# A change to a kernel

A Trainium2 kernel in raw Bass. Each change is traced through the code before it is run; then its result is given, and at the end why.

## The inputs

From the reference program:

~~~python
kernel_name = 'mk_decoder_postln_d1_seqx_r4_2cb7d6'
~~~

The reference program's inputs, by name, type and shape:

~~~text
x: float32 [2, 512, 512]
ctx_2048: float32 [2, 1024, 512]
L0_attn_wq_codes: float32 [512, 2048]
L0_attn_wq_scales: float32 [16, 2048]
L0_attn_bq: float32 [2048]
L0_attn_wk_codes: float32 [512, 2048]
L0_attn_wk_scales: float32 [16, 2048]
L0_attn_bk: float32 [2048]
L0_attn_wv_codes: float32 [512, 2048]
L0_attn_wv_scales: float32 [16, 2048]
L0_attn_bv: float32 [2048]
L0_attn_wo_codes: float32 [2048, 512]
L0_attn_wo_scales: float32 [64, 512]
L0_attn_bo: float32 [512]
L0_xattn_W_qkv: float32 [1536, 512]
L0_xattn_W_o: float32 [512, 512]
L0_xattn_beta_q: float32 []
L0_xattn_beta_k: float32 []
L0_xattn_gate: float32 []
L0_xattn_log_tau: float32 []
L0_ffn_w_gate_up: float32 [4096, 512]
L0_ffn_w_down: float32 [512, 2048]
~~~

## The kernel

This version passes the check below. Parts that the changes do not touch are left out, as marked.

~~~python
from contextlib import ExitStack, nullcontext
import concourse.bass as bass
from concourse import mybir
F32 = mybir.dt.float32
F32R = mybir.dt.float32r
BF16 = mybir.dt.bfloat16
I32 = mybir.dt.int32
ALU = mybir.AluOpType
ACT = mybir.ActivationFunctionType
AX = mybir.AxisListType.X
NB, S, D = 2, 512, 512
NH, HD = 16, 128
# ... lines 13 to 18 left out
NJ = 32
HB = [(2 * p + i, b) for p in range(6) for b in range(2) for i in range(2)]
HB += [(12 + i, b) for b in range(2) for i in range(4)]
WJ = []
for _j, (_h, _b) in enumerate(HB):
    WJ.append(WJ[_j - 2] if _j >= 2 and HB[_j - 2][0] == _h else _j)
AVEND = {(_h // 4, _b): _j for _j, (_h, _b) in enumerate(HB)}
# ... lines 26 to 28 left out
    def up(self, key=0):
        self.n += self.step
        self.value[key] = self.n
        return self.sem, self.step
    def at(self, key=0):
        return self.sem, self.value[key] if self.known else 0
    def settle(self):
        self.n, self.known = 0, True
class Chain:
    def __init__(self, sem, keys):
        self.sem, self.value = sem, {key: n + 1 for n, key in enumerate(keys)}
    def up(self, key):
        return self.sem, 1
    def at(self, key):
        return self.sem, self.value[key]
    def before(self, key):
        return self.sem, self.value[key] - 1
# ... lines 46 to 48 left out
    def wait_ge(self, sem, value):
        if self.reached.get(id(sem), 0) < value:
            self.reached[id(sem)] = value
            self.engine.wait_ge(sem, value)
# ... lines 53 to 60 left out
class Search:
    def __init__(self):
        self.ready, self.done, self.live = set(), set(), {0: [0, 0], 1: [1, 0]}
        self.order = self._order()
    def _order(self):
        made = []
        while self.live:
            for z in sorted(self.live):
                n, s = self.live[z]
# ... lines 70 to 72 left out
                self.live[z][1] += 1
                if s == 15:
                    self.done.add(n)
                    self.live[z] = [n + 2, 0]
                    if n + 2 > 7:
                        del self.live[z]
                    continue
                yield made
                made = []
# ... lines 82 to 87 stand in the diff
            out += next(self.order, [])
        return out
def o_tile(i):
    j, qt = divmod(i, 4)
    return (j // 2 - 1, 2 * (j % 2) + qt - 2) if qt >= 2 and j >= 2 else None
def v_tile(i):
    j, qt = divmod(i, 4)
    u = j % 8
# ... lines 96 to 104 left out
def pieces_at(i):
# ... lines 106 to 109 left out
    if qt in (1, 2) and j + 3 < NJ and WJ[j + 3] == j + 3:
# ... lines 111 to 114 left out
LASTPIECE = [piece for i in range(4 * NJ) for piece in pieces_at(i)][-1]
# ... lines 116 to 119 left out
def low_plan():
    queue = [(-1, ("v", 0, kt)) for kt in range(4)]
    looks, early, late, col, seen, full = {}, {}, {}, {}, {}, []
    for i in range(-1, 4 * NJ):
# ... lines 124 to 145 left out
def ring_plan():
# ... lines 147 to 152 left out
    for i in range(4 * NJ):
        j, qt = divmod(i, 4)
        if qt < 2 and j + 1 < NJ:
            take("qk", j + 1, qt)
        if qt == 0 and j > 0:
            take("av", j - 1)
        if o_tile(i):
            for h in range(2):
                take("o", *o_tile(i), h)
        if v_tile(i):
            take("v", *v_tile(i))
        for key in SUMS_EARLY.get(i, []) + SUMS_LATE.get(i, []):
            take("sum", key)
        if i == 4:
            take("factor")
        if i == 114:
            take("borow")
        if j == 30 and qt in (1, 2):
            take("x2t", 2 * qt - 2)
            take("x2t", 2 * qt - 1)
        if i in (123, 124):
            take("qx", 2 * (i - 123))
            take("qx", 2 * (i - 123) + 1)
        if i in (125, 126):
            take("xs", i - 125, 0)
            take("xs", i - 125, 1)
    take("av", NJ - 1)
    for tt in range(4):
        for h in range(2):
            take("o", NJ // 2 - 1, tt, h)
    return bank
BANK = ring_plan()
def row_writers(r):
    b, tt = divmod(r, 4)
    qs = [2 * p + b for p in range(6)]
    out = ["bo1"] + [(q, h) for q in qs for h in range(2)]
    if b == 0 and tt < 2:
        out += [(12, 0), (12, 1), (13, 0), (13, 1), "bo2"]
    elif b == 0:
        out += [(12, 0), (12, 1), "bo2", (13, 0), (13, 1)]
    else:
# ... lines 194 to 200 stand in the diff
        P = [top.enter_context(nc.psum_tensor(f"p{i}", [128, 512], F32)) for i in range(8)]
        def sbt(ctx, name, shape, dt=F32):
            return ctx.enter_context(nc.sbuf_tensor(name, shape, dt))
        acc = sbt(top, "acc", [128, 8, 512])
        ident = sbt(top, "ident", [128, 128])
        bqk_t = sbt(top, "bqk_t", [128, 32])
        nms = sbt(top, "nms", [128, 4])
        rs = sbt(top, "rs", [128, 8])
# ... lines 209 to 241 left out
        CB = sbt(ph1, "CB", [128, 512])
        BO = sbt(ph1, "BO", [128, 512])
# ... lines 244 to 267 left out
        OBUF = SX0[:, :].rearrange("p (s c) -> p s c", s=2)
        ONE = SX0[:, :].rearrange("p (s c) -> p s c", s=2)
        bv_f = mv[:, :, :].rearrange("p a b -> p (a b)")
        sr = SX0[:, 0:512].rearrange("p (w c) -> p w c", w=2)
        sx_ = SX0[:, 512:1024].rearrange("p (w c) -> p w c", w=2)
        tiny = st6[:, 0:3, :].rearrange("p a (b c) -> p (a b) c", c=2)
        tinyi = st6[:, 3:6, :].bitcast(I32).rearrange("p a (b c) -> p (a b) c", c=2)
        ref, dif, neq, cm, tmp, cc, rc = (tiny[:, i] for i in range(7))
        mski, k1 = tinyi[:, 0], tinyi[:, 1, 0:1]
# ... lines 277 to 282 stand in the diff
        def hh(n):
            return CN2[:, 0] if n == 2 * NM - 1 else HH[:, n % 2]
        def cols(t, width=128):
            return slice(t * width, (t + 1) * width)
        def quad(ap):
            return ap.rearrange("p (a c) -> p a c", a=4)
        def halves_of(piece):
            kind, n, a = piece
# ... lines 291 to 320 left out
        oproj, oscl = sig("oproj"), sig("oscl")
        rows = [Chain(top.enter_context(nc.semaphore(f"s_row{r}")), row_writers(r)) for r in range(8)]
        bias_sum, borowp, borow = sig("bias_sum"), sig("borowp"), sig("borow")
# ... lines 324 to 343 left out
        def released(q, tt, h):
            return (oscl, (q, tt)) if scaled_by_act(q, tt, h) else (rows[4 * HB[2 * q][1] + tt], (q, h))
        def o_added(n):
            q, tt = divmod(n, 4)
            return rows[4 * HB[2 * q][1] + tt].at((q, 1))
        def sync(e, w):
# ... lines 350 to 362 left out
            def load_piece(piece):
                kind, n, a = piece
                before = in_slot[len(slot) % 4]
# ... lines 366 to 368 left out
                elif kind == "o":
                    k = load_raw(piece, wo[n])
                    ssrc = so[4 * n:4 * n + 4, :].unsqueeze(1).to_broadcast((4, 32, 512))
                else:
                    h = HB[n][0]
# ... lines 374 to 377 left out
                w.wait_ge(*low_done(before).at(before))
# ... lines 379 to 381 left out
            for kt in range(4):
                e.dma_start(acc[:, kt], xT[0][:, cols(kt, 512)]).then_inc(*x_in[kt].up())
            slot["qk", 0, 1], in_slot[1] = 1, ("qk", 0, 1)
            e.dma_start(bqk_t[:, :], bqk).then_inc(*bqk_in.up())
            e.dma_start(CB[:, :], sv[:, 0:512].unsqueeze(1).to_broadcast((16, 8, 512))).then_inc(*sv0_in.up())
            for kt in range(2):
                load_raw(("v", 0, kt), wv[0, kt])
            for a, src, ss in ((0, wq, sq), (1, wk, sk)):
                e.dma_start(ONE[:, a], src[1]).then_inc(*one_in[2 * a].up())
                e.dma_start(BO[:, cols(a)], blocks8(ss, 1)).then_inc(*one_in[2 * a + 1].up())
# ... lines 392 to 395 left out
            for kt in range(4):
                e.dma_start(acc[:, 4 + kt], xT[1][:, cols(kt, 512)]).then_inc(*x_in[4 + kt].up())
            for i in range(4 * NJ):
# ... lines 399 to 412 left out
                if i == 3:
                    for b in range(2):
                        w.wait_ge(*x_hi.at((b, 3)))
                        w.wait_ge(*x_lo.at((b, 3)))
                        e.dma_start(acc[:, 4 * b:4 * b + 4, :], xn[:, 4 * b:4 * b + 4, :]).then_inc(*acc_in[b].up())
                if i == 0:
                    w.wait_ge(*w_hi.at(("qk", 1, 1)))
                    w.wait_ge(*w_lo_p.at(("qk", 1, 1)))
                    e.dma_start(BO[:, :], bo.to_broadcast((128, 512))).then_inc(*bo_in.up())
# ... lines 422 to 458 left out
            for n in range(2, 2 * NM + 1):
# ... lines 460 to 469 left out
                if n == NM:
                    for r in range(4):
                        w.wait_ge(*rows[r].at("ln3"))
                        e.dma_start(out[r], acc[:, r]).then_inc(*stored.up(r))
            for r in range(4, 8):
                w.wait_ge(*rows[r].at("ln3"))
                e.dma_start(out[r], acc[:, r]).then_inc(*stored.up(r))
            w.wait_ge(*stored.at(7))
        def tensor(e, w):
            regs = {n: e.alloc_register("lo_" + n) for n in ("qk", "v", "o")}
            held = {}
            def claim(k, by, key):
# ... lines 482 to 484 left out
                return P[k]
# ... lines 486 to 491 left out
            for _ in range(WARM):
                e.matmul(P[7][:, 0:128], one, one, start=True, stop=True)
            for a in range(2):
                ps = claim(BANK["qk", 0, a], qk_lo, (0, a))
# ... lines 496 to 504 left out
            v_bank = [2, 3, 4, BANK["v", 0, 0, 3]]
            def v_first(kt):
                for tt in range(4):
                    if kt == 0:
                        claim(v_bank[tt], v_lo, (0, 0, tt))
                    ps, c = P[v_bank[tt]][:, :], cols(tt)
# ... lines 511 to 532 left out
            def proj_qk(j, a):
                b, s, piece = HB[j][1], j % 2, ("qk", WJ[j], a)
                wh, wl, xh, xl = WQK[:, s, a, 0], WQK[:, s, a, 1], XT[:, b, 0], XT[:, b, 1]
                branch = HB[j][0] >= 2
# ... lines 537 to 540 left out
                ps = claim(BANK["qk", j, a], qk_lo, (j, a))[:, :]
# ... lines 542 to 554 left out
            def proj_v(g, b, tt):
# ... lines 556 to 561 left out
                ps = claim(BANK["v", g, b, tt], v_lo, (g, b, tt))[:, :]
# ... lines 563 to 577 left out
            def attend(j):
                h, b = HB[j]
# ... lines 580 to 582 left out
                ps = claim(BANK["av", j], ot_lo, j)[:, :]
# ... lines 584 to 590 left out
            def proj_o(q, tt):
                p, c = HB[2 * q][0] // 2, cols(tt)
                if tt == 0:
                    load_flag("o", ("o", p))
                for h in range(2):
# ... lines 596 to 598 left out
                    ps = claim(BANK["o", q, tt, h], *released(q, tt, h))[:, :]
# ... lines 600 to 604 left out
            def add_lows(key):
                n, c = low_size(key), LOWCOL[key] % 4
                w.wait_ge(*low_abs.at(LOWPIECES[key][-1]))
                ps = claim(BANK["sum", key], low_flag, key)
                e.matmul(ps[0:1, 0:n], ones[:, 0:1], mag[:, c, 0:n], start=True, stop=True).then_inc(*low_sum.up(key))
            def row_T(r, ps, by):
                for kt in range(4):
                    m = e.transpose(ps[:, cols(kt)], acc[:, r, cols(kt)], ident[:, :])
                m.then_inc(*by.up(r))
            def q_proj(b, m, k, half=None):
# ... lines 615 to 619 left out
                ps = (claim(k, qx_hi if b else qx_lo_d, (b, m)) if h0 == 0 else P[k])[:, q]
# ... lines 621 to 640 left out
            for i in range(4 * NJ):
                j, qt = divmod(i, 4)
                if qt < 2 and j + 1 < NJ:
# ... lines 644 to 648 left out
                if o_tile(i):
                    proj_o(*o_tile(i))
# ... lines 651 to 653 left out
                    add_lows(key)
                if qt < 3:
                    transposed(i)
                if i + 2 < 4 * NJ:
                    scores(i + 2)
                for key in SUMS_LATE.get(i, []):
                    add_lows(key)
                if i == 4:
                    ps = claim(BANK["factor",], factor_d, "neq")
                    w.wait_ge(*factor_d.at(("dif", 1)))
                    e.matmul(ps[:, 0:2], one, dif, start=True, stop=True).then_inc(*factorp.up())
                if i == 114:
                    ps = claim(BANK["borow",], borow, 0)
                    w.wait_ge(*bias_sum.at(NH - 1))
                    e.matmul(ps[:, :], one, CB[:, :], start=True, stop=True).then_inc(*borowp.up())
                if j == 30 and qt in (1, 2):
                    for r in (2 * qt - 2, 2 * qt - 1):
                        ps = claim(BANK["x2t", r], x2_lo_d, r)
                        w.wait_ge(*rows[r].at("ln1"))
                        row_T(r, ps, x2p)
                if i in (123, 124):
                    for m in (2 * (i - 123), 2 * (i - 123) + 1):
                        q_proj(0, m, BANK["qx", m])
                if i in (125, 126):
                    for hf in range(2):
                        x_scores(i - 125, hf, BANK["xs", i - 125, hf])
            x_scores(2, 0, 0)
            attend(NJ - 1)
            x_scores(2, 1, 1)
            for tt in range(4):
                proj_o(NJ // 2 - 1, tt)
            x_scores(3, 0, 0)
            def x2_T(r):
                ps = claim(r, x2_hi, r)
                w.wait_ge(*rows[r].at("ln1"))
# ... lines 689 to 709 left out
            def x_values(n, ms, banks, q):
# ... lines 711 to 714 left out
                for m, k in zip(ms, banks):
# ... lines 716 to 718 left out
                    ps, c = P[k][:, q], cols(m)
# ... lines 720 to 723 left out
            def x_out(r, k):
# ... lines 725 to 727 left out
                ps = claim(k, rows[r], "cross")[:, :]
# ... lines 729 to 735 left out
            def x3_T(r, k):
                ps = claim(k, x3_lo, r)
                w.wait_ge(*rows[r].at("ln2"))
                row_T(r, ps, x3p)
            def gate_up(n, banks, half=None):
# ... lines 741 to 743 left out
                for a in range(2):
# ... lines 745 to 747 left out
                    ps = (claim(k, gate if a else silu, n) if h0 == 0 else P[k])[:, c]
# ... lines 749 to 756 left out
            def down(n, tt):
# ... lines 758 to 760 left out
                if m == 0:
                    claim(tt, rows[4 * (n // NM) + tt], "ffn")
                ps, h, d = P[tt][:, :], hh(n), WD[:, n % 3]
# ... lines 764 to 832 left out
        def scalar(e, w):
# ... lines 834 to 837 left out
            def high(piece):
# ... lines 839 to 848 left out
                e.activation(halves_of(piece)[0], src, ACT.Copy).then_inc(*w_hi.up(piece))
            def x_high(b, kt):
                w.wait_ge(*x_in[4 * b + kt].at())
                e.activation(XT[:, b, 0, kt], acc[:, 4 * b + kt], ACT.Copy).then_inc(*x_hi.up((b, kt)))
            def qk_high(j, a):
                h, s = HB[j][0], j % 2
# ... lines 855 to 858 left out
                e.activation(QK[:, s, a, 0], P[BANK["qk", j, a]][:, :], ACT.Identity,
                             bias=bqk_t[:, a * 16 + h:a * 16 + h + 1]).then_inc(*qk_hi.up((j, a)))
            def v_high(g, b, tt):
                k = (2, 3, 4, 7)[tt] if (g, b) == (0, 0) else BANK["v", g, b, tt]
                w.wait_ge(*vproj.at((g, b, tt)))
                e.activation(V[:, b, 0, tt], P[k][:, :], ACT.Copy).then_inc(*v_hi.up((g, b, tt)))
            def exponential(i):
# ... lines 866 to 869 left out
                e.activation(PR[:, i % 2, :], P[i % 2][:, :], ACT.Exp, bias=nms[:, i % 4:i % 4 + 1],
                             scale=ssc[:, 0:1] if HB[j][0] > 1 else SC,
# ... lines 872 to 880 left out
            def low_total(key):
                c, n = LOWCOL[key], low_size(key)
                w.wait_ge(*low_sum.at(key))
                e.activation(fsum[:, 0:n], P[BANK["sum", key]][0:1, 0:n], ACT.Copy,
                             accum_out=flag[:, c:c + 1]).then_inc(*low_flag.up(key))
            def pt_high(i):
                j, qt = divmod(i, 4)
                w.wait_ge(*ptr.at(i))
                e.activation(PT[:, 0, :, cols(qt)], quad(P[2 + i % 2][:, :]), ACT.Copy).then_inc(*pt_hi.up(i))
            def ot_high(j):
                w.wait_ge(*av.at(j))
                e.activation(OT[:, j % 4, 0], P[BANK["av", j]][:, :], ACT.Copy).then_inc(*ot_hi.up(j))
            def o_scale(q, tt):
                j, n = 2 * q + 1, 4 * q + tt
                w.wait_ge(*oproj.at((q, tt, 1)))
                w.wait_ge(*recip.at(j))
                if n >= 2:
# ... lines 898 to 904 stand in the diff
                if table.n:
                    w.wait_ge(table.sem, table.n)
                e.activation(dm[:, 0:1], eps_t[:, 0:1], f).then_inc(*table.up(table.n))
            def ln_std(key, r0, n):
                for r in range(r0, r0 + n):
                    w.wait_ge(*mean.at((key, r)))
                w.wait_ge(*const.at("eps"))
                e.activation(sd[:, r0:r0 + n], mv[:, r0:r0 + n, 1], ACT.Sqrt,
                             bias=eps_t[:, 0:1]).then_inc(*std.up((key, r0)))
            def conv(key, dst):
                k = slot[key]
                w.wait_ge(*raw_in[k].at(key))
                e.activation(dst, RAW[:, k, :], ACT.Copy).then_inc(*c_hi.up(key))
# ... lines 918 to 923 left out
            def conv_ct(b, n):
                if b == 0:
                    w.wait_ge(*proj.at((31, 1)))
                elif n < 4:
                    w.wait_ge(*score.at(127))
                else:
                    w.wait_ge(*av.at(31))
                conv(("ct", b, n), CT[b][:, n // 2, 0, cols(n % 2, 512)])
            made = {"cn": 0}
            def conv_cn(k=1):
                for _ in range(k):
                    n = made["cn"]
                    if n == 32:
                        return
                    made["cn"] += 1
                    if n < 2:
                        w.wait_ge(*pt_lo.at(127))
# ... lines 941 to 947 stand in the diff
                        b = (n - 5) // 16
                        w.wait_ge(*avxp.at((n - 5, 2 * ((n - 5) // 8 % 2) + 1 if b else 3)))
                    conv(("cn", n, 0), cn(n)[:, 0])
            def conv_gu(n):
                if n < 2 * NM:
                    for a in range(2):
                        w.wait_ge(*gup.at((n - 2, 1, 1)) if n > 1 else xsp.at((3, 1)))
                        conv(("gu", n, a), WF[:, 2 * (n % 2) + a, 0])
# ... lines 956 to 961 left out
            def staged(src, dst, free, tag, key, done, taken, low):
                s = stage_n["n"] % 2
                stage_n["n"] += 1
                w.wait_ge(*done.at(key))
# ... lines 966 to 971 left out
                e.activation(quad(buf) if tag == "T" else buf, src, ACT.Copy).then_inc(*taken.up(key))
                stage_free[s] = (low, key)
                return s
            def x2_high(r, direct):
                src, dst = quad(P[BANK["x2t", r] if direct else r][:, :]), X2T[:, 0, :, cols(r % 4)]
# ... lines 977 to 979 left out
                e.activation(dst, src, ACT.Copy).then_inc(*x2_hi.up(r))
            def qx_high(b, m):
                ps = P[4 + m if b else BANK["qx", m]][:, :]
                w.wait_ge(*qxp.at((b, m, 1)))
                w.wait_ge(*av.at(AVEND[3, b]))
                if b:
# ... lines 986 to 989 left out
                    e.activation(SG[:, s, :], ps, ACT.Copy).then_inc(*qx_cp.up((b, m)))
                    stage_free[s] = (qx_lo_p, (b, m))
                e.activation(QX[:, b, 0, m], ps, ACT.Copy).then_inc(*qx_hi.up((b, m)))
            def xs_copy(n, hf, k):
# ... lines 994 to 1001 left out
                e.activation(sx(n)[:, cols(hf, 512)], P[k][:, :], ACT.Copy,
                             scale=cf[:, 7:8]).then_inc(*xs_out.up((n, hf)))
                if hf and n != 1:
                    topk.ready.add(n)
            def search(steps):
                for n, s in steps:
                    if s == 13:
                        w.wait_ge(*top8.at((n, 6)))
                        w.wait_ge(*negmax.at(n))
                        e.activation(WX[n % 2], sx(n), ACT.Exp, bias=nmx[:, n:n + 1]).then_inc(*pexp.up(n))
# ... lines 1012 to 1033 left out
            for i in range(4 * NJ):
                j, qt = divmod(i, 4)
                if qt < 2 and j + 1 < NJ:
# ... lines 1037 to 1041 left out
                if o_tile(i) and scaled_by_act(*o_tile(i), 1):
                    o_scale(*o_tile(i))
# ... lines 1044 to 1051 left out
                if i + 2 < 4 * NJ:
                    exponential(i + 2)
                for piece in LOOKS.get(i, []):
                    look(piece)
                if i:
                    for piece in pieces_at(i - 1):
                        high(piece)
                if i == 16:
                    w.wait_ge(*small_in.at("scal"))
                    e.activation(cf[:, 0:1], sc_t[:, 0:1], ACT.Exp, scale=-1.0).then_inc(*coef_a.up(0))
                    e.activation(cf[:, 1:2], sc_t[:, 1:2], ACT.Exp).then_inc(*coef_a.up(1))
                if i == 114:
                    w.wait_ge(*borowp.at())
                    w.wait_ge(*rows[7].at("bo1"))
                    e.activation(BO[:, :], P[BANK["borow",]][:, :], ACT.Copy).then_inc(*borow.up())
                if j in (28, 29) and qt >= 2:
                    conv_xw(0, 2 * (j - 28) + qt - 2)
                if (j, qt) == (29, 3):
                    ln_std(1, 0, 4)
                if j == 30 and qt in (1, 2):
                    for r in (2 * qt - 2, 2 * qt - 1):
                        x2_high(r, True)
                if 122 <= i <= 124:
                    for n in range(3 * (i - 122), min(3 * (i - 121), 8)):
                        conv_ct(0, n)
# ... lines 1077 to 1079 left out
                if i in (125, 126):
                    for hf in range(2):
                        xs_copy(i - 125, hf, BANK["xs", i - 125, hf])
                    search(topk.run(i - 124))
                if i >= 126:
                    for n in (2 * (i - 126), 2 * (i - 126) + 1):
                        conv_ct(1, n)
                if i == 127:
                    topk.ready.add(1)
                    search(topk.run(2))
            xs_copy(2, 0, 0)
            search(topk.run(1))
# ... lines 1092 to 1104 stand in the diff
            x2_high(5, False)
            xs_copy(3, 1, 1)
            search(topk.run(2))
            x2_high(6, False)
            x2_high(7, False)
            act_table(ACT.Exp)
            conv_gu(0)
            search(topk.run(4))
# ... lines 1113 to 1126 left out
            search(topk.until(1))
            def px_high(n, hf, k):
                src = quad(P[k][:, :])
# ... lines 1130 to 1133 left out
                e.activation(dst, src, ACT.Copy).then_inc(*px_hi.up((n, hf)))
            def ox_high(b, ms, banks, q, n):
                for m, k in zip(ms, banks):
                    w.wait_ge(*avxp.at((n, m)))
                    e.activation(OX[:, 0, m, q], P[k][:, q], ACT.Copy).then_inc(*ox_hi.up((b, m, q.stop)))
            def x3_high(r, k):
                w.wait_ge(*x3p.at(r))
                w.wait_ge(*xsp.at((7, 1)))
                e.activation(X3[r // 4][:, 0, :, cols(r % 4)], quad(P[k][:, :]), ACT.Copy).then_inc(*x3_hi.up(r))
            def gate_act(n, banks):
# ... lines 1144 to 1147 left out
                e.activation(HF[:, n % 2, :], P[banks[0]][:, :], ACT.Silu).then_inc(*silu.up(n))
# ... lines 1149 to 1154 left out
                e.activation(hh(n)[:, 0], HF[:, n % 2, :], ACT.Copy).then_inc(*h_hi.up(n))
# ... lines 1156 to 1163 left out
            conv_cn(3)
            for kt in range(8):
                if kt < 3:
                    conv_cn()
                if kt < 7:
                    search(topk.run(2 if kt < 2 or kt > 5 else 1))
            ox_high(0, M4, M4, LEFT, 7)
            conv_cn(2)
# ... lines 1172 to 1182 stand in the diff
            search(topk.run(2))
            ln_std(2, 0, 2)
            for n in range(3):
                conv_wd(n)
            for kt in range(8):
                if kt < 3:
                    conv_cn()
                if kt < 4:
# ... lines 1191 to 1196 left out
            ln_std(2, 2, 2)
# ... lines 1198 to 1206 left out
            def px_pair(n):
                search(topk.until(n))
                for hf in range(2):
                    px_high(n, hf, 6 + hf)
            for n in range(2, 2 * NM + 1):
                if n in (7, 12):
                    px_pair(5 if n == 7 else 7)
                if n == 14:
                    search(topk.until(4))
                    search(topk.until(5))
                    ln_std(2, 4, 2)
# ... lines 1218 to 1233 left out
                if n == 14:
                    search(topk.until(6))
                    search(topk.until(7))
                    ln_std(2, 6, 2)
# ... lines 1238 to 1243 left out
                if n == NM:
                    act_table(ACT.Sqrt)
                    ln_std(3, 0, 4)
# ... lines 1247 to 1251 left out
            def last_apply(tt):
                r = 4 + tt
                w.wait_ge(*last_bias.at(tt))
                e.activation(acc[:, r], acc[:, r], ACT.Identity, bias=nms[:, tt:tt + 1],
                             scale=rstd[:, r:r + 1]).then_inc(*rows[r].up("ln3"))
# ... lines 1257 to 1263 left out
        def vector(e, w):
            topk = Search()
            def multiply(piece):
# ... lines 1267 to 1273 left out
                else:
                    w.wait_ge(*sv0_in.at())
                    e.tensor_tensor(raw, raw, CB[:, :], ALU.mult).then_inc(*mul_d.up(piece))
# ... lines 1277 to 1283 left out
            def x_low(b, kt):
                w.wait_ge(*x_hi.at((b, kt)))
                e.tensor_tensor(XT[:, b, 1, kt], acc[:, 4 * b + kt], XT[:, b, 0, kt],
                                ALU.subtract).then_inc(*x_lo.up((b, kt)))
            def qk_low(j, a):
                h, s = HB[j][0], j % 2
                w.wait_ge(*qk_hi.at((j, a)))
                w.wait_ge(*bqk_in.at())
                e.scalar_tensor_tensor(out=QK[:, s, a, 1], in0=P[BANK["qk", j, a]][:, :],
                                       scalar=bqk_t[:, a * 16 + h:a * 16 + h + 1], in1=QK[:, s, a, 0],
                                       op0=ALU.add, op1=ALU.subtract).then_inc(*qk_lo.up((j, a)))
            def v_low(g, b, tt):
                k = (2, 3, 4, 7)[tt] if (g, b) == (0, 0) else BANK["v", g, b, tt]
                w.wait_ge(*v_hi.at((g, b, tt)))
                e.tensor_tensor(V[:, b, 1, tt], P[k][:, :], V[:, b, 0, tt], ALU.subtract).then_inc(*v_lo.up((g, b, tt)))
            def maximum(i):
# ... lines 1300 to 1302 left out
                e.tensor_scalar(JK[:, :], P[i % 2][:, :], ssc[:, 1:2] if HB[i // 4][0] > 1 else -SC, None,
                                ALU.mult, ALU.min, accum_out=nms[:, i % 4:i % 4 + 1]).then_inc(*smax.up(i))
            def reciprocals(j):
                w.wait_ge(*sexp.at(4 * j + 3))
                if j >= 4 and scaled_by_act(j // 2 - 2, 3, j % 2):
                    w.wait_ge(*oscl.at((j // 2 - 2, 3)))
                e.reciprocal(ri[:, 4 * (j % 4):4 * (j % 4) + 4],
                             rs[:, 4 * (j % 2):4 * (j % 2) + 4]).then_inc(*recip.up(j))
            def pt_low(i):
                j, qt = divmod(i, 4)
                w.wait_ge(*pt_hi.at(i))
                e.tensor_tensor(PT[:, 1, :, cols(qt)], quad(P[2 + i % 2][:, :]), PT[:, 0, :, cols(qt)],
                                ALU.subtract).then_inc(*pt_lo.up(i))
            def ot_low(j):
                w.wait_ge(*ot_hi.at(j))
                e.tensor_tensor(OT[:, j % 4, 1], P[BANK["av", j]][:, :], OT[:, j % 4, 0],
                                ALU.subtract).then_inc(*ot_lo.up(j))
            def o_add(q, tt, h):
                j, r = 2 * q + h, 4 * HB[2 * q][1] + tt
                w.wait_ge(*oproj.at((q, tt, h)))
                w.wait_ge(*recip.at(j))
                w.wait_ge(*rows[r].before((q, h)))
                e.scalar_tensor_tensor(out=acc[:, r], in0=P[BANK["o", q, tt, h]][:, :],
                                       scalar=ri[:, 4 * (j % 4) + tt:4 * (j % 4) + tt + 1], in1=acc[:, r],
                                       op0=ALU.mult, op1=ALU.add).then_inc(*rows[r].up((q, h)))
            def ln_stats(key, rs_, writer):
                for r in rs_:
                    w.wait_ge(*rows[r].at(writer))
                    e.bn_stats(st6[:, r, :], acc[:, r]).then_inc(*stats.up((key, r)))
                for r in rs_:
                    w.wait_ge(*stats.at((key, r)))
                    e.bn_aggr(mv[:, r, :], st6[:, r, :]).then_inc(*mean.up((key, r)))
            def ln_rstd(key, r0, n):
                w.wait_ge(*std.at((key, r0)))
                e.reciprocal(rstd[:, r0:r0 + n], sd[:, r0:r0 + n]).then_inc(*rstds.up((key, r0)))
            def ln_apply(key, r, r0):
                w.wait_ge(*rstds.at((key, r0)))
                e.tensor_scalar(acc[:, r], acc[:, r], mv[:, r, 0:1], rstd[:, r:r + 1],
                                ALU.subtract, ALU.mult).then_inc(*rows[r].up(f"ln{key}"))
            def search(steps):
                for n, s in steps:
                    z, src = n % 2, sx(n) if s < 2 else WX[n % 2]
                    m = m8[:, z, :]
                    if s == 0 or s < 13:
                        if s < 2:
                            w.wait_ge(*xs_out.at((n, 1)))
                            if n > 1:
                                w.wait_ge(*pmask.at(n - 2))
                            elif n:
                                w.wait_ge(*oproj.at((14, 3, 1)))
                            else:
                                w.wait_ge(*mul_p.at(LASTPIECE))
                    if s < 13 and s % 2 == 0:
                        r = s // 2
                        if r:
                            w.wait_ge(*repl.at((n, r - 1)))
                            w.wait_ge(*negmax.at(n))
                        e.max(m, src).then_inc(*top8.up((n, r)))
                        if r == 0:
                            w.wait_ge(*top8.at((n, 0)))
                            e.tensor_scalar(nmx[:, n:n + 1], m[:, 0:1], -1.0, None,
                                            ALU.mult).then_inc(*negmax.up(n))
                    elif s < 13:
                        r = s // 2
                        w.wait_ge(*top8.at((n, r)))
                        e.match_replace(WX[z], m, src, -3.0e38).then_inc(*repl.up((n, r)))
                    elif s == 14:
                        w.wait_ge(*pexp.at(n))
                        e.scalar_tensor_tensor(out=sx(n), in0=sx(n), scalar=m[:, 5:6], in1=WX[z], op0=ALU.is_ge,
                                               op1=ALU.mult, accum_out=rsx[:, n:n + 1]).then_inc(*pmask.up(n))
                    elif s == 15:
                        w.wait_ge(*pmask.at(n))
                        e.reciprocal(rix[:, n:n + 1], rsx[:, n:n + 1]).then_inc(*prec.up(n))
# ... lines 1376 to 1393 left out
            def factor(i):
# ... lines 1395 to 1408 left out
                if i == 4:
                    w.wait_ge(*factorp.at())
                    e.tensor_scalar(neq, P[BANK["factor",]][:, 0:2], 0.0, None, ALU.is_gt).then_inc(*factor_d.up("neq"))
                    w.wait_ge(*factor_d.at("neq"))
                    e.tensor_scalar(mski, neq, 8388607.0, -8388608.0, ALU.mult, ALU.add).then_inc(*factor_d.up("mask"))
# ... lines 1414 to 1418 left out
                if i == 7:
# ... lines 1420 to 1424 left out
                    e.tensor_scalar(tmp, cm, -1.0, 1.0, ALU.mult, ALU.add).then_inc(*factor_d.up("t1"))
                if i == 8:
# ... lines 1427 to 1429 left out
                    e.tensor_tensor(cc, tmp, cm, ALU.add).then_inc(*factor_d.up("cc"))
# ... lines 1431 to 1442 left out
            def coefficients():
                w.wait_ge(*coef_a.at(0))
                e.tensor_scalar(cf[:, 2:3], cf[:, 0:1], 1.0, None, ALU.add).then_inc(*coef_d.up("a"))
# ... lines 1446 to 1448 left out
                e.tensor_scalar(cf[:, 4:5], cf[:, 3:4], -1.0, 1.0, ALU.mult, ALU.add).then_inc(*coef_d.up("c"))
                e.tensor_scalar(cf[:, 5:6], cf[:, 3:4], sc_t[:, 2:3], None, ALU.mult).then_inc(*coef_d.up("d"))
                w.wait_ge(*coef_d.at("d"))
                e.scalar_tensor_tensor(out=cf[:, 6:7], in0=cf[:, 4:5], scalar=sc_t[:, 3:4], in1=cf[:, 5:6],
                                       op0=ALU.mult, op1=ALU.add).then_inc(*coef_d.up("e"))
# ... lines 1454 to 1457 left out
            def x2_low(r):
                w.wait_ge(*x2_hi.at(r))
                c = cols(r % 4)
                e.tensor_tensor(X2T[:, 1, :, c], quad(P[BANK["x2t", r]][:, :]), X2T[:, 0, :, c],
                                ALU.subtract).then_inc(*x2_lo_d.up(r))
            def qx_low(m):
                w.wait_ge(*qx_hi.at((0, m)))
                e.tensor_tensor(QX[:, 0, 1, m], P[BANK["qx", m]][:, :], QX[:, 0, 0, m],
                                ALU.subtract).then_inc(*qx_lo_d.up((0, m)))
            def value_bias(piece):
# ... lines 1468 to 1470 left out
                if h == 0:
                    w.wait_ge(*small_in.at("bv"))
                    e.tensor_scalar(CB[:, :], raw, bv_f[:, 0:1], None, ALU.mult).then_inc(*bias_sum.up(0))
                else:
                    w.wait_ge(*bias_sum.at(h - 1))
                    e.scalar_tensor_tensor(out=CB[:, :], in0=raw, scalar=bv_f[:, h:h + 1], in1=CB[:, :],
                                           op0=ALU.mult, op1=ALU.add).then_inc(*bias_sum.up(h))
            for i in range(4 * NJ):
# ... lines 1479 to 1481 left out
                if o_tile(i):
                    o_add(*o_tile(i), 0)
                if i + 2 < 4 * NJ:
                    maximum(i + 2)
                if qt < 2 and j + 1 < NJ:
# ... lines 1487 to 1491 left out
                if o_tile(i) and not scaled_by_act(*o_tile(i), 1):
                    o_add(*o_tile(i), 1)
# ... lines 1494 to 1508 left out
                if (j, qt) == (29, 1):
                    ln_stats(1, [0, 1], row_writers(0)[-6])
                if (j, qt) == (29, 3):
                    ln_stats(1, [2, 3], row_writers(2)[-6])
                    ln_rstd(1, 0, 4)
                if j == 30 and qt < 2:
                    for r in (2 * qt, 2 * qt + 1):
                        ln_apply(1, r, 0)
# ... lines 1517 to 1521 left out
                        qx_low(m)
                if i in (125, 126):
                    topk.ready.add(0)
                    search(topk.run(i - 124))
                if i == 127:
                    topk.ready.add(1)
                    search(topk.run(2))
            search(topk.run(1))
# ... lines 1530 to 1551 stand in the diff
            search(topk.run(8))
            search(topk.run(2))
            search(topk.run(2))
            topk.ready.add(4)
            search(topk.run(2))
            search(topk.run(2))
            topk.ready.add(5)
            search(topk.run(2))
            search(topk.until(1))
            search(topk.run(2))
            topk.ready.add(6)
            search(topk.run(2))
            search(topk.run(2))
            topk.ready.add(7)
# ... lines 1566 to 1568 left out
            def ox_low(b, ms, banks, q):
                for m, k in zip(ms, banks):
                    w.wait_ge(*ox_hi.at((b, m, q.stop)))
                    e.tensor_tensor(OX[:, 1, m, q], P[k][:, q], OX[:, 0, m, q],
                                    ALU.subtract).then_inc(*ox_lo.up((b, m, q.stop)))
            def cross_add(r, k):
                w.wait_ge(*wop.at(r))
                w.wait_ge(*rows[r].before("cross"))
                w.wait_ge(*prec.at(r))
                e.scalar_tensor_tensor(out=acc[:, r], in0=P[k][:, :], scalar=rix[:, r:r + 1], in1=acc[:, r],
                                       op0=ALU.mult, op1=ALU.add).then_inc(*rows[r].up("cross"))
            def ln2(r, steps=0):
                ln_stats(2, [r, r + 1], "cross")
                search(topk.run(steps))
                ln_rstd(2, r, 2)
                ln_apply(2, r, r)
                ln_apply(2, r + 1, r)
            def x3_low(r, k):
                c = cols(r % 4)
                w.wait_ge(*x3_hi.at(r))
                e.tensor_tensor(X3[r // 4][:, 1, :, c], quad(P[k][:, :]), X3[r // 4][:, 0, :, c],
                                ALU.subtract).then_inc(*x3_lo.up(r))
            def gate_mul(n, banks):
# ... lines 1592 to 1594 left out
                e.tensor_tensor(hf, P[banks[1]][:, :], hf, ALU.mult).then_inc(*gate.up(n))
                w.wait_ge(*h_hi.at(n))
                if 2 <= n < 2 * NM - 1:
                    w.wait_ge(*downp.at((n - 2, 3)))
                e.tensor_tensor(hh(n)[:, 1], hf, hh(n)[:, 0], ALU.subtract).then_inc(*h_lo.up(n))
            ALL, LEFT, RIGHT, M4 = slice(0, 512), slice(0, 256), slice(256, 512), range(4)
            ox_low(0, M4, M4, LEFT)
            search(topk.run(2))
            search(topk.until(0))
            cross_add(0, 4)
# ... lines 1605 to 1612 stand in the diff
                e.tensor_tensor(PX[:, 1, 4 * hf:4 * hf + 4, c], quad(P[6 + hf][:, :]),
                                PX[:, 0, 4 * hf:4 * hf + 4, c], ALU.subtract).then_inc(*px_lo_d.up((3, hf)))
            ln2(0, 2)
            for kt in range(8):
                if kt < 4:
                    search(topk.run(1))
                if kt in (4, 5):
                    x3_low(kt - 4, 2 + kt)
# ... lines 1621 to 1630 left out
            for n in range(2, 2 * NM + 1):
                if n in (7, 12):
                    search(topk.until(5 if n == 7 else 7))
                if n == 14:
                    search(topk.until(4))
                    cross_add(4, 6)
                    search(topk.until(5))
# ... lines 1638 to 1644 left out
                if n in (6, 11):
                    search(topk.until(4 if n == 6 else 6))
# ... lines 1647 to 1651 left out
                if n == 14:
                    search(topk.until(6))
                    cross_add(6, 6)
                    search(topk.until(7))
# ... lines 1656 to 1661 left out
                if n == NM:
                    for tt in range(4):
                        w.wait_ge(*downp.at((NM - 1, tt)))
                        w.wait_ge(*rows[tt].before("ffn"))
                        e.tensor_tensor(acc[:, tt], P[tt][:, :], acc[:, tt], ALU.add).then_inc(*rows[tt].up("ffn"))
                    ln_stats(3, range(4), "ffn")
                    ln_rstd(3, 0, 4)
                    for r in range(4):
                        ln_apply(3, r, 0)
            def last_row(tt):
                r = 4 + tt
                w.wait_ge(*downp.at((2 * NM - 1, tt)))
                w.wait_ge(*rows[r].before("ffn"))
                e.tensor_tensor(acc[:, r], P[tt][:, :], acc[:, r], ALU.add).then_inc(*rows[r].up("ffn"))
            def last_stats(tt):
                r = 4 + tt
                w.wait_ge(*rows[r].at("ffn"))
                e.bn_stats(st6[:, r, :], acc[:, r]).then_inc(*stats.up((3, r)))
                w.wait_ge(*stats.at((3, r)))
                e.bn_aggr(mv[:, r, :], st6[:, r, :]).then_inc(*mean.up((3, r)))
            def last_rstd(tt):
# ... lines 1683 to 1689 left out
                else:
                    e.tensor_scalar(acc[:, r], acc[:, r], mv[:, r, 0:1], rstd[:, r:r + 1],
                                    ALU.subtract, ALU.mult).then_inc(*rows[r].up("ln3"))
# ... lines 1693 to 1704 left out
        def gpsimd(e, w):
            def multiply(piece):
                kind, n, a = piece
                if piece[:2] == ("qk", 1):
                    raw, scales = ONE[:, a], BO[:, cols(a)]
                    w.wait_ge(*one_in[2 * a].at())
                    w.wait_ge(*one_in[2 * a + 1].at())
                elif piece == ("qk", 0, 1):
# ... lines 1713 to 1715 left out
                elif piece[:2] == ("v", 0):
                    raw, scales = RAW[:, slot[piece], :], CB[:, :]
# ... lines 1718 to 1736 left out
                    w.wait_ge(*oproj.at((2 * (n // 2 - 2) + 1, 3, 1)))
                hi, lo = halves_of(piece)
                e.tensor_tensor(lo, raw, hi, ALU.subtract).then_inc(*w_lo_p.up(piece))
            def add_bias(r, which):
                if which == "bo1":
                    w.wait_ge(*acc_in[r // 4].at())
                    w.wait_ge(*bo_in.at())
                else:
# ... lines 1745 to 1750 stand in the diff
            def conv_xw(a, kt):
                if a == 0:
                    w.wait_ge(*vproj.at((3, 1, 3)))
                else:
                    w.wait_ge(*qxp.at((1, 3, 1)))
                conv(("xw", a, kt), XW[:, 0, kt], XW[:, 1, kt])
            def conv_ct(b, n):
                c = cols(n % 2, 512)
                if b == 0:
                    w.wait_ge(*proj.at((31, 1)))
                elif n < 4:
                    w.wait_ge(*score.at(127))
                else:
                    w.wait_ge(*av.at(31))
                conv(("ct", b, n), CT[b][:, n // 2, 0, c], CT[b][:, n // 2, 1, c])
            made = {"cn": 0, "stage": 0}
            def conv_cn(k=1):
                for _ in range(k):
# ... lines 1769 to 1774 left out
                    elif n < 5:
# ... lines 1776 to 1789 left out
            def staged_low(hi, lo, done, by, key, four):
                buf = SG[:, made["stage"] % 2, :]
                made["stage"] += 1
                w.wait_ge(*done.at(key))
# ... lines 1794 to 1807 left out
            multiply(("qk", 0, 1))
            multiply(("v", 0, 0))
            multiply(("v", 0, 2))
            multiply(("v", 0, 3))
            multiply(("qk", 1, 0))
            multiply(("qk", 1, 1))
            low(("qk", 1, 0))
            low(("qk", 1, 1))
# ... lines 1816 to 1827 stand in the diff
                            low(piece)
                for piece in pieces_at(i):
                    multiply(piece)
                if j in (1, 3):
                    add_bias(2 * (j - 1) + qt, "bo1")
                if 115 <= i <= 122:
                    add_bias(i - 115, "bo2")
                if j in (28, 29) and qt >= 2:
                    conv_xw(0, 2 * (j - 28) + qt - 2)
                if 122 <= i <= 124:
                    for n in range(3 * (i - 122), min(3 * (i - 121), 8)):
                        conv_ct(0, n)
# ... lines 1840 to 1845 stand in the diff
                x2_low(r)
            conv_gu(0)
            for m in range(4):
                staged_low(QX[:, 1, 0, m], QX[:, 1, 1, m], qx_hi, qx_lo_p, (1, m), False)
            conv_gu(1)
            conv_cn(2)
            for kt in range(4):
                conv_xw(1, kt)
# ... lines 1854 to 1902 left out
def kernel(**inputs):
# ... lines 1904 to 1910 left out
    def rows(w):
# ... lines 1912 to 1916 left out
    arrays = {
# ... lines 1918 to 1927 left out
        "xwq": rows(a["L0_xattn_W_qkv"][:512].T), "xwo": rows(a["L0_xattn_W_o"].T),
# ... lines 1929 to 1946 left out
~~~

## The check

Each version is built for the chip and then run in the instruction-level simulator with its race detector on. The run must end, and the outputs must be finite and agree with the reference within bounds. A version can fail by a data race, a semaphore race, a deadlock, NaN or inf, wrong values, a read of memory that it has not written, or a refusal by the build. The simulator fills memory that was never written with NaN and refuses most reads of bytes that still belong to an earlier tile.

## Change 1, to the kernel above

~~~diff
--- before.py
+++ after.py
@@ -82,6 +82,15 @@
         yield made
     def run(self, k):
         return [x for _ in range(k) for x in next(self.order, [])]
+    def alone(self, n):
+        z = n % 2
+        assert self.live[z][0] == n
+        out = [(n, s) for s in range(self.live[z][1], 16)]
+        self.done.add(n)
+        self.live[z] = [n + 2, 0]
+        if n + 2 > 7:
+            del self.live[z]
+        return out
     def until(self, n):
         out = []
         while n not in self.done:
@@ -194,7 +203,7 @@
         out += ["bo2", (14, 0), (14, 1), (15, 0), (15, 1)]
     return out + ["ln1", "cross", "ln2", "ffn", "ln3"]
 def scaled_by_act(q, tt, h):
-    return h == 1 and (q < 13 or q == 13 and tt < 2)
+    return h == 1 and not (q == 13 and tt >= 2)
 def decoder_layer(nc, xT, xn, wq, sq, wk, sk, wv, sv, wo, so, bqk, bv, bo,
                   xwq, xwo, ctxT, ctxn, scal, wg, wu, wd, rq, rk, out):
     with ExitStack() as top:
@@ -277,6 +286,8 @@
         refi, cmi = ref.bitcast(I32), cm.bitcast(I32)
         def sx(n):
             return (SX0[:, :], SCLW[:, 1, :])[n] if n < 2 else SX[:, n - 1, :]
+        def scaled_at(n):
+            return OBUF[:, n % 2] if n < 54 else (CB, BO)[n % 2][:, :]
         def cn(n):
             s = n % 5
             return CN[:, s] if s < 2 else CN2[:, s - 2]
@@ -898,7 +909,10 @@
                     w.wait_ge(*o_added(n - 2))
                 for a in range(2):
                     w.wait_ge(*masked_in[a].at())
-                e.activation(OBUF[:, n % 2], P[BANK["o", q, tt, 1]][:, :], ACT.Copy,
+                if n >= 54:
+                    w.wait_ge(*borowp.at())
+                    w.wait_ge(*rows[7].at("bo2"))
+                e.activation(scaled_at(n), P[BANK["o", q, tt, 1]][:, :], ACT.Copy,
                              scale=ri[:, 4 * (j % 4) + tt:4 * (j % 4) + tt + 1]).then_inc(*oscl.up((q, tt)))
             def act_table(f):
                 w.wait_ge(*const.at("eps"))
@@ -941,7 +955,7 @@
                         w.wait_ge(*sexp.at(127))
                         w.wait_ge(*ptr.at(127))
                         w.wait_ge(*borowp.at())
-                        w.wait_ge(*rows[7].at("bo2"))
+                        w.wait_ge(*rows[7].at((15, 1)))
                     elif n < 5:
                         w.wait_ge(*xsp.at((7, 1)))
                     else:
@@ -1092,13 +1106,14 @@
             ot_high(NJ - 1)
             xs_copy(2, 1, 1)
             search(topk.run(1))
-            for n in range(4, 8):
-                conv_ct(1, n)
-            search(topk.run(3))
+            for tt in range(4):
+                o_scale(NJ // 2 - 1, tt)
+                conv_ct(1, 4 + tt)
             act_table(ACT.Sqrt)
             ln_std(1, 4, 2)
+            search(topk.run(3))
+            ln_std(1, 6, 2)
             search(topk.run(1))
-            ln_std(1, 6, 2)
             xs_copy(3, 0, 0)
             search(topk.run(1))
             x2_high(4, False)
@@ -1172,11 +1187,11 @@
             search(topk.run(4))
             search(topk.until(0))
             search(topk.until(1))
-            search(topk.until(2))
+            search(topk.alone(2))
             for hf in range(2):
                 px_high(2, hf, 6 + hf)
             conv_cn()
-            search(topk.until(3))
+            search(topk.alone(3))
             for hf in range(2):
                 px_high(3, hf, 6 + hf)
             conv_cn(2)
@@ -1530,22 +1545,19 @@
             topk.ready.add(2)
             search(topk.run(1))
             ot_low(NJ - 1)
-            search(topk.run(3))
+            search(topk.run(1))
             for tt in range(4):
                 o_add(NJ // 2 - 1, tt, 0)
-                o_add(NJ // 2 - 1, tt, 1)
-                if tt == 1:
-                    ln_stats(1, [4, 5], (15, 1))
-                    ln_rstd(1, 4, 2)
-                elif tt == 2:
-                    ln_apply(1, 4, 4)
-                    ln_apply(1, 5, 4)
+            ln_stats(1, [4, 5], (15, 1))
             ln_stats(1, [6, 7], (15, 1))
+            ln_rstd(1, 4, 2)
+            ln_apply(1, 4, 4)
+            ln_apply(1, 5, 4)
             search(topk.run(1))
             ln_rstd(1, 6, 2)
             ln_apply(1, 6, 6)
             ln_apply(1, 7, 6)
-            search(topk.run(1))
+            search(topk.run(3))
             topk.ready.add(3)
             search(topk.run(2))
             search(topk.run(4))
@@ -1605,8 +1617,8 @@
             search(topk.run(2))
             search(topk.until(1))
             cross_add(1, 5)
-            search(topk.until(2))
-            search(topk.until(3))
+            search(topk.alone(2))
+            search(topk.alone(3))
             for hf in range(2):
                 c = cols(3)
                 w.wait_ge(*px_hi.at((3, hf)))
@@ -1745,6 +1757,11 @@
                     w.wait_ge(*borow.at())
                     w.wait_ge(*rows[r].before("bo2"))
                 e.tensor_tensor(acc[:, r], acc[:, r], BO[:, :], ALU.add).then_inc(*rows[r].up(which))
+            def add_scaled(q, tt):
+                r = 4 * HB[2 * q][1] + tt
+                w.wait_ge(*oscl.at((q, tt)))
+                w.wait_ge(*rows[r].before((q, 1)))
+                e.tensor_tensor(acc[:, r], scaled_at(4 * q + tt), acc[:, r], ALU.add).then_inc(*rows[r].up((q, 1)))
             def conv(key, hi, lo):
                 w.wait_ge(*c_hi.at(key))
                 e.tensor_tensor(lo, RAW[:, slot[key], :], hi, ALU.subtract).then_inc(*c_lo.up(key))
@@ -1816,12 +1833,7 @@
             for i in range(4 * NJ):
                 j, qt = divmod(i, 4)
                 if o_tile(i) and scaled_by_act(*o_tile(i), 1):
-                    q, tt = o_tile(i)
-                    r = 4 * HB[2 * q][1] + tt
-                    w.wait_ge(*oscl.at((q, tt)))
-                    w.wait_ge(*rows[r].before((q, 1)))
-                    e.tensor_tensor(acc[:, r], OBUF[:, (4 * q + tt) % 2], acc[:, r],
-                                    ALU.add).then_inc(*rows[r].up((q, 1)))
+                    add_scaled(*o_tile(i))
                 if i >= 2:
                     for piece in pieces_at(i - 2):
                         if piece[0] != "v":
@@ -1840,6 +1852,8 @@
                 if i >= 126:
                     for n in (2 * (i - 126), 2 * (i - 126) + 1):
                         conv_ct(1, n)
+            for tt in range(4):
+                add_scaled(NJ // 2 - 1, tt)
             for n in range(4, 8):
                 conv_ct(1, n)
             for r in range(4, 8):
~~~

### Trace

1. The hunks, in order.
- H1: new `Search.alone(n)`, which returns the remaining steps of search `n` and edits `live` and `done`.
- H2: `scaled_by_act` now also holds for q=14, 15 with h=1. This changes `released`, `reciprocals`, and which engine adds `(q,1)` to `rows`.
- H3: `scaled_at(n)` gives `OBUF` for n<54, otherwise `CB` (even n) or `BO` (odd n).
- H4: `o_scale` writes `scaled_at(n)` and waits on `borowp` and `rows[7]` "bo2".
- H5: scalar `conv_cn` for n<2 waits on `rows[7]` (15,1).
- H6: the scalar tail gains `o_scale(15,tt)`, and search steps move.
- H7, H9: `until(2)`, `until(3)` become `alone` on scalar and vector.
- H8: the vector tail loses `o_add(15,tt,1)`, and ln and search steps move.
- H10 to H12: gpsimd `add_scaled`, called in the loop and four times in the tail.

2. Indices. `o_tile(i)` gives q=14 at j=30 (i=122, 123; tt=0, 1) and j=31 (i=126, 127; tt=2, 3). So n=56..59 use CB, BO, CB, BO, and q=15 (n=60..63) repeats the pattern. `HB[28]` and `HB[30]` have b=1, so the rows are 4..7. n=54, 55 (q=13, tt≥2) stay on vector.

3. Reuse of CB and BO. Is CB still read when n=56 writes it? The matmul at i=114 reads CB, and `w.wait_ge(*borowp.at())` closes that. BO is read by `add_bias(r,"bo2")` for r=0..7 at i=115..122. The wait names `rows[7]` "bo2" only, the last of those Pool reads, each core working on its own partitions. Reuse two tiles later is closed by `w.wait_ge(*o_added(n - 2))`. For n=56 that wait names vector's `o_add(13,2,1)` at i=118, which is earlier.

4. Is there a cycle at i=122? Gpsimd runs `add_scaled(14,0)` at the top of the loop body, and it waits on `oscl.at((14,0))`. `add_bias(i - 115, "bo2")` with r=7 comes later in that same iteration, since 122−115=7. Scalar `o_scale(14,0)` has n=4·14+0=56≥54, so it executes `w.wait_ge(*rows[7].at("bo2"))` before its activation.

5. Checking the positions. For i=122, `divmod` gives j=30, qt=2. `o_tile` gives (30//2−1, 2·0+2−2) = (14, 0). `scaled_by_act(14,0,1)` is now true.
- Gpsimd program order at i=122 is `add_scaled(14,0)`, then `low`, `multiply`, then `add_bias(7,"bo2")`.
- The diff context places `add_scaled(*o_tile(i))` directly after `j, qt = divmod(i, 4)`. The printed `if 115 <= i <= 122:` follows it.

6. Can the wait value be met without that add? For b=1, `row_writers` is "bo1", 12 entries for the six qs, then `"bo2", (14,0), (14,1), (15,0), (15,1)`. So "bo2" has value 14 on `s_row7`.
- Before i=122, row 7 has 13 increments.
- The other incrementers of row 7 are vector `o_add(14,3,0)`, which waits on `before((14,0))` = 14, and later ones that wait on higher values.
- Only `add_bias(7,"bo2")` can raise 13 to 14.
- The `else:` branch header is printed at line 193, and the `out +=` line in the diff belongs to it, so this list holds for rows 4..7.

7. Can `oscl.at((14,0))` be met otherwise? `oscl` counts scalar's `o_scale` activations in order. Scaled tiles before it are q=0..12 (52 tiles) plus (13,0) and (13,1), which makes 54. So (14,0) has value 55, and only that activation provides it. Gpsimd's `wait_ge` sits in its stream ahead of the `add_bias` instruction. The Trainium skill, "PSUM — Partial Sum Buffer", states that the ScalarE, VectorE and GpSimdE queues are strict FIFO, so the later add cannot pass the blocked one.

8. The cycle. Gpsimd waits for `oscl` ≥ 55. Scalar waits for `s_row7` ≥ 14 before incrementing `oscl`. The increment to 14 comes from a gpsimd instruction behind gpsimd's wait. Before the change, `scaled_by_act(14,0,1)` was false, so gpsimd had no such wait at i=122, which fits the passing version. The `reached` cache only drops a wait whose value that engine already waited for, and scalar has waited on row 7 only up to "bo1" (value 1) and earlier `o_added` values of at most 13. The wait for 14 is therefore emitted. The cycle is independent of timing.

9. Could the build stop earlier? The assert in `alone(2)` needs `live[0][0] == 2`, and in `alone(3)` `live[1][0] == 3`.
- Step totals: the scalar tail had 1+3+1+1 and now has 1+3+1+1, with `xs_copy(3,0,0)` between. The vector tail had 3+1+1 and now has 1+1+3.
- The totals match the passing version, so `live` at the `alone` call equals the state at the former `until(2)`.
- Whether search 2 was already done by then depends on lines 70 to 72 and on omitted call sites, which are left out.
- About 29 steps precede it on vector after `ready.add(2)`. Search 2 starts only after search 0's 16 steps, so it may be near its end. The printed lines do not decide this.

10. `alone` edits `live` while `_order` is suspended. The loop iterates over `sorted(self.live)`, a copy, and no `del` happens for n=2, 3 because n+2 ≤ 7. No key error arises.

11. Operand legality. The scalar activation reads PSUM and writes fp32 SBUF [128,512]. Gpsimd `tensor_tensor` reads CB or BO and `acc`, all in SBUF. Both are legal, and no new space is allocated.

12. The remaining places.
- `released(14,tt,1)` now gives `oscl`, and keys (14,tt) and (15,tt) are all incremented by scalar.
- `reciprocals(j)` uses `j // 2 - 2` ≤ 13 with tt=3, so it is unchanged.
- The removed `o_add(15,tt,1)` took waits on `oproj`, `recip` and `rows.before`. `o_scale` carries the first two and `add_scaled` the third.
- In the tail, gpsimd `add_scaled(15,tt)` needs vector `o_add(15,tt,0)` and scalar `o_scale(15,tt)`. Scalar then runs `conv_ct(1,4+tt)`, and gpsimd's matching `conv_ct` comes after, so there is no cycle there.
- H5 guards CB and BO, which appear to be aliased later, until `add_scaled(15,3)`.
- None of this tail is reached.

13. Earlier faults. Up to i=121, the only changes are `scaled_at(n)` returning `OBUF[:, n % 2]` as before and the refactored `add_scaled`, which carries identical waits. No new race comes before the cycle.

14. Weighing. The cycle of steps 4 to 8 at i=122 holds on every schedule and rests wholly on printed lines. The assert in `alone` is an open possibility resting on omitted lines, so it ranks below. The forecast is that the kernel builds, then gpsimd and scalar wait on each other for ever at i=122, and the other engines stall behind them.

Verdict before the run: it deadlocks (chance of passing: 3 in 100).

### Result

The version deadlocked.

~~~text
DeadlockException: Deadlock detected!
simulate(): machine quiescent with 21 timeline(s) still parked — deadlock:
  core 0 I-10862: parked on SemWait { wait: SyncWait { sync_type: semaphore, id: 169, ant_name: Some("s_row7"), wait_mode: sem_ge_imm, wait_value: Some(14), wait_reg: None }, receive_overhead_ns: 8 }
  core 0 I-12254: parked on SemWait { wait: SyncWait { sync_type: semaphore, id: 161, ant_name: Some("s_oscl"), wait_mode: sem_ge_imm, wait_value: Some(55), wait_reg: None }, receive_overhead_ns: 8 }
  core 0 I-320: parked on SemWait { wait: SyncWait { sync_type: semaphore, id: 188, ant_name: Some("s_c_lo"), wait_mode: sem_ge_imm, wait_value: Some(5), wait_reg: None }, receive_overhead_ns: 0 }
[cut]
~~~

## Trying a fix

Steps 4 to 8 found this: `s_row7` at 14 is scalar's "bo2" wait, `s_oscl` at 55 gpsimd's in `add_scaled(14, 0)`. Tile n=56 writes only `CB`, which `borowp` already frees. A repair must keep the `s_row7` wait for `BO`, the odd tiles, and drop it for even ones.

~~~diff
--- before.py
+++ after.py
@@ -912,4 +912,5 @@
                 if n >= 54:
                     w.wait_ge(*borowp.at())
+                if n >= 54 and n % 2:
                     w.wait_ge(*rows[7].at("bo2"))
                 e.activation(scaled_at(n), P[BANK["o", q, tt, 1]][:, :], ACT.Copy,
~~~

Scalar can now write `CB` for n=56, so gpsimd passes `add_scaled(14, 0)` and reaches `add_bias(7, "bo2")` in iteration 122. The first `BO` tile is n=57 in iteration 123, whose wait for 14 can then be met. The tail, never reached before, may hide a second fault: left-out readers of `CB` or `BO`, later tensors on their bytes, or the moved search steps. The printed waits there look complete, so a pass is likely. Chance of passing: 77 in 100.

The patched version passed the check.

The run confirms that the first `BO` tile, n=57 in iteration 123, can take its wait and that the tail completes in the simulator; the patched version was not run on a chip. The patch cures the fault and gives up nothing of the change. "A repair must keep" the wait and "drop it for even ones" is too strong: `add_bias` for row 7 could also go ahead of `add_scaled` in iteration 122. The forecast's left-out readers were a guess.

## Why change 1 failed

The rule comes from the code: each engine's `wait_ge` blocks what follows it in that engine's stream, so a wait must not stand ahead of an instruction that the awaited engine needs first. The `add_bias` line stood at i=122 in the original kernel too, but there (14,0,1) was not scaled by scalar, so gpsimd had no `oscl` wait ahead of it in that iteration.

A chip would hang too (not run): the Trainium skill, "Debugging Trainium Hangs", names unsatisfiable semaphore waits as a cause of hangs.

The trace in hindsight. Step 4 raised the cycle, and steps 6 and 7 fixed its two values, both of which the message prints. Step 3 had already noted that n=56 goes to `CB` and that `borowp` closes its last read, which is what the patched version uses.

Step 1 is false where it says that H2 changes `reciprocals`: as step 12 finds, that function asks `scaled_by_act` only for q up to 13, where its answers stay the same.

Step 9 is false in one count: "About 29 steps precede it on vector after `ready.add(2)`". The printed `run` calls between that line and `alone(2)` add up to 40, besides the `until` calls.

Step 9 left the `alone` assert open on left-out lines; the kernel built and ran, so the assert holds. Step 12's "appear to be aliased later" was a guess about left-out lines, and the results do not settle it.

To carry over. When a change makes one engine wait for a buffer's last reader and a second engine wait for the first, find the loop trip of that last reader. If it stands after the new wait in the second engine's stream, even within the same trip, and that wait needs an increment that the first engine makes only after its own wait for the reader, the waits form a cycle. Check also that each wait is for the buffer that the tile in hand really writes.
